# A change to a kernel

A Trainium2 kernel in Tile. Each change is traced through the code before it is run; then its result is given, and at the end why.

## The inputs

From the reference program:

~~~python
kernel_name = 'mk_decoder_postln_d2_seqx_r4_f333b7'
~~~

The reference program's inputs, by name, type and shape:

~~~text
x: float32 [4, 512, 512]
ctx_1024: float32 [4, 512, 256]
fside_BxSx2_0: float32 [4, 512, 2]
L0_attn_Wq: float32 [512, 512]
L0_attn_bq: float32 [512]
L0_attn_Wk: float32 [512, 512]
L0_attn_bk: float32 [512]
L0_attn_Wv: float32 [512, 512]
L0_attn_bv: float32 [512]
L0_attn_Wo: float32 [512, 512]
L0_attn_bo: float32 [512]
L0_xattn_Wq: float32 [128, 256]
L0_xattn_bq: float32 [128]
L0_xattn_Wk: float32 [128, 256]
L0_xattn_bk: float32 [128]
L0_ffn_down_w: float32 [512, 256]
L0_ffn_down_b: float32 [256]
L0_ffn_up_w: float32 [256, 512]
L0_ffn_up_b: float32 [512]
L0_ffn_router_w: float32 [512, 8]
L0_ffn_router_b: float32 [8]
L0_ffn_shared_w1: float32 [256, 256]
L0_ffn_shared_b1: float32 [256]
L0_ffn_shared_w2: float32 [256, 256]
L0_ffn_shared_b2: float32 [256]
L0_ffn_core_w: float32 [512, 512]
L0_ffn_core_b: float32 [512]
L0_ffn_e0_w1: float32 [256, 256]
L0_ffn_e0_b1: float32 [256]
L0_ffn_e0_w2: float32 [256, 256]
L0_ffn_e0_b2: float32 [256]
L0_ffn_e1_w1: float32 [256, 512]
L0_ffn_e1_b1: float32 [512]
L0_ffn_e1_w2: float32 [512, 256]
L0_ffn_e1_b2: float32 [256]
L0_ffn_e2_w1: float32 [256, 768]
L0_ffn_e2_b1: float32 [768]
L0_ffn_e2_w2: float32 [768, 256]
L0_ffn_e2_b2: float32 [256]
L0_ffn_e3_w1: float32 [256, 1024]
L0_ffn_e3_b1: float32 [1024]
L0_ffn_e3_w2: float32 [1024, 256]
L0_ffn_e3_b2: float32 [256]
L0_ffn_e4_w1: float32 [256, 256]
L0_ffn_e4_b1: float32 [256]
L0_ffn_e4_w2: float32 [256, 256]
L0_ffn_e4_b2: float32 [256]
L0_ffn_e5_w1: float32 [256, 512]
L0_ffn_e5_b1: float32 [512]
L0_ffn_e5_w2: float32 [512, 256]
L0_ffn_e5_b2: float32 [256]
L0_ffn_e6_w1: float32 [256, 768]
L0_ffn_e6_b1: float32 [768]
L0_ffn_e6_w2: float32 [768, 256]
L0_ffn_e6_b2: float32 [256]
L0_ffn_e7_w1: float32 [256, 1024]
L0_ffn_e7_b1: float32 [1024]
L0_ffn_e7_w2: float32 [1024, 256]
L0_ffn_e7_b2: float32 [256]
L1_attn_Wqkv: float32 [512, 3072]
L1_attn_Wo: float32 [2048, 512]
L1_xattn_Wq: float32 [512, 512]
L1_xattn_Wkv: float32 [256, 1024]
L1_xattn_Wout: float32 [512, 512]
L1_xattn_bout: float32 [512]
L1_ffn_w_gate: float32 [2048, 512]
L1_ffn_w_up: float32 [2048, 512]
L1_ffn_w_down: float32 [512, 2048]
~~~

## The kernel

This version passes the check below. Parts that the changes do not touch are left out, as marked.

~~~python
from contextlib import ExitStack
import numpy as np
import concourse.bass as bass
import concourse.tile as tile
from concourse import mybir
from concourse._compat import with_exitstack
F32 = mybir.dt.float32
BF16 = mybir.dt.bfloat16
I32 = mybir.dt.int32
AF = mybir.ActivationFunctionType
ALU = mybir.AluOpType
AX = mybir.AxisListType
PSUM = bass.MemoryType.PSUM
P = 128
B, S, F = 4, 512, 512
T = B * S
CTX = 256
L = 256
HID = [256, 512, 768, 1024, 256, 512, 768, 1024]
N_EXP = len(HID)
COST_LAMBDA = 1e-07
H1 = 16
D1 = 128
INNER = 2048
LN_EPS = 1e-05
Q_EPS = 1e-05
MASK_NEG = -2.3819763e38
ROUND = 12582912.0
TWO_PI_HI = 6.28125
TWO_PI_LO = float(np.float64(2 * np.pi) - 6.28125)
PI_IN = 3.1415925
C_ID, C_PERM, C_MASK, C_LT, C_COST, C_EVEN, C_ODD, C_FC, C_FS, C_B2W, C_ROW0, C_ROW1, C_SEL = (
    0, 128, 256, 384, 448, 456, 457, 458, 459, 460, 461, 462, 463)
C_BELOW, C_BASE = 591, 719
N_CONST = 727
ROOM, BLOCK, MORE = T, 512, 384
B_Q, B_K, B_XQ, B_XK, B_DOWN, B_E1 = 0, 4, 8, 9, 10, 12
N_HCH = sum(HID) // P
N_COLS = B_E1 + N_HCH + L // P
R_BV, R_BO, R_CORE, R_UP, R_OUT = range(5)
# ... lines 41 to 67 left out
    cos, sin = np.cos(ang), np.sin(ang)
# ... lines 69 to 71 left out
def decoder_kernel(ctx: ExitStack, tc: tile.TileContext, a: dict, out: bass.AP):
    nc = tc.nc
    wp = ctx.enter_context(tc.tile_pool(name="weights", bufs=10))
    xp = ctx.enter_context(tc.tile_pool(name="resid", bufs=1))
    cp = ctx.enter_context(tc.tile_pool(name="const", bufs=1))
    ap = ctx.enter_context(tc.tile_pool(name="act", bufs=1))
    tp = ctx.enter_context(tc.tile_pool(name="tmp", bufs=4))
    sp = ctx.enter_context(tc.tile_pool(name="small", bufs=2))
    dp = ctx.enter_context(tc.tile_pool(name="lists", bufs=1, space=bass.MemoryType.DRAM))
    pools, held = {}, ExitStack()
    def open_pools(space_of):
        held.close()
        pools.clear()
        for name, (bufs, space) in space_of.items():
            kind = {"space": PSUM} if space else {}
            pools[name] = held.enter_context(tc.tile_pool(name=name, bufs=bufs, **kind))
    WIDE = {"pp": (1, False), "ps_s": (3, True), "ps_t": (2, True), "ps_m": (3, True)}
    ctx.callback(held.close)
    V, A, G, PE = nc.vector, nc.scalar, nc.gpsimd, nc.tensor
    def act(tag, free, bufs=1, dtype=F32):
        return ap.tile([P, *free], dtype, tag=tag, name=tag, bufs=bufs)
    def tmp(dtype=F32):
        return tp.tile([P, 512], dtype, tag="tmp", name="tmp")
    def small(n, tag, bufs=2):
        return sp.tile([P, n], F32, tag=tag, name=tag, bufs=bufs)
    def prob(tag, free, bufs, dtype=F32):
        return pools["pp"].tile([P, *free], dtype, tag=tag, name=tag, bufs=bufs)
    def pss():
        return pools["ps_s"].tile([P, 512], F32, tag="s", name="ps_s")
    def pst(dtype=F32):
        if "ps_t" not in pools:
            return psm(dtype)
        return pools["ps_t"].tile([P, 512], dtype, tag="t", name="ps_t")
    def psm(dtype=F32):
        return pools["ps_m"].tile([P, 512], dtype, tag="m", name="ps_m")
    def psb():
        return pools["ps_b"].tile([P, 2, 512], F32, tag="b", name="ps_b")
    def weight(free=(2048,), dtype=F32):
        return wp.tile([P, *free], dtype, tag="w", name="w")
    def load(src, free):
        w = weight(free)
        nc.sync.dma_start(w, src)
        return w
    def rows(w):
        return w.rearrange("(k p) n -> p k n", p=P)
    def tk(t):
        return slice(t * P, (t + 1) * P)
    def cols(b):
        return slice(b * S, (b + 1) * S)
    def mm(ps, lhs, rhs):
        n = len(lhs)
        for i, (x, y) in enumerate(zip(lhs, rhs)):
            PE.matmul(ps, lhsT=x, rhs=y, start=(i == 0), stop=(i == n - 1))
    kc = cp.tile([P, N_CONST], F32, tag="kc", name="kc")
    nc.sync.dma_start(kc, a["k_cols"])
    bc = cp.tile([P, N_COLS], F32, tag="bc", name="bc")
    nc.sync.dma_start(bc, a["b_cols"])
    pos_of = cp.tile([2 * B, P], F32, tag="pos_of", name="pos_of")
    nc.sync.dma_start(pos_of, a["k_pos"])
    ident = kc[:, C_ID:C_ID + P]
    perm = kc[:, C_PERM:C_PERM + P]
    causal_mask = kc[:, C_MASK:C_MASK + P]
    identb = cp.tile([P, P], BF16, tag="identb", name="identb")
    V.tensor_copy(identb, ident)
    ones = cp.tile([P, P], F32, tag="ones", name="ones")
    G.memset(ones, 1.0)
    def bias_row(i):
        t = ap.tile([P, 512], F32, tag="bias", name="bias", bufs=2)
        nc.sync.dma_start(t, a["b_rows"][i].partition_broadcast(P))
        return t
    def load_xt(b):
        xt = act("xT", [4, S])
        nc.sync.dma_start(xt, rows(a["xT"])[:, :, cols(b)])
        return xt
    xt0 = load_xt(0)
# ... lines 147 to 152 left out
    X = []
    for t in range(T // P):
        x = xp.tile([P, F], F32, tag=f"x{t}", name=f"x{t}")
        nc.sync.dma_start(x, a["x"][tk(t), :])
        X.append(x)
    hidden_of = dp.tile([N_EXP * ROOM, L], F32, tag="hidden", name="hidden")
    result_of = dp.tile([N_EXP * ROOM, L], F32, tag="result", name="result")
    zeros = weight()
    G.memset(zeros, 0.0)
    def clear(i):
        per = N_EXP * ROOM // 16
        for x in (hidden_of, result_of):
            nc.sync.dma_start(x[i * per:(i + 1) * per, :].rearrange("(p r) n -> p (r n)", p=P), zeros)
# ... lines 166 to 168 left out
    def layernorm(b):
        mv = small(8, "mv")
        for i in range(4):
            st = sp.tile([P, 6], F32, tag="bn", name="bn")
            V.bn_stats(st, X[4 * b + i])
            V.bn_aggr(mv[:, 2 * i:2 * i + 2], st)
        rstd = small(4, "rstd")
        A.activation(rstd, mv.rearrange("p (t s) -> p t s", s=2)[:, :, 1], AF.Sqrt, bias=LN_EPS)
        V.reciprocal(rstd, rstd)
        for i in range(4):
            x = X[4 * b + i]
            V.tensor_scalar(x, x, mv[:, 2 * i:2 * i + 1], rstd[:, i:i + 1], ALU.subtract, ALU.mult)
    def transposed(b):
        xt = act("xT", [4, S])
        for k in range(4):
            pt = pst()
            for t in range(4):
                PE.transpose(pt[:, tk(t)], X[4 * b + t][:, tk(k)], ident)
            if k % 2:
                V.tensor_copy(xt[:, k, :], pt)
            else:
                A.copy(xt[:, k, :], pt)
        return xt
    def softmax_scores(q, k, causal=False):
        ps, sums, nmax = [], small(4, "sums", 3), small(4, "nmax", 3)
        for qi in range(4):
            n = (qi + 1) * P if causal else S
            s = pss()
            PE.matmul(s[:, :n], lhsT=q[:, tk(qi)], rhs=k[:, :n], start=True, stop=True)
            if causal:
                V.tensor_tensor(s[:, tk(qi)], s[:, tk(qi)], causal_mask, ALU.add)
            V.tensor_reduce(nmax[:, qi:qi + 1], s[:, :n], AX.X, ALU.max, negate=True)
            p = prob("P", [S], 8)
            A.activation(p[:, :n], s[:, :n], AF.Exp, bias=nmax[:, qi:qi + 1],
# ... lines 203 to 205 left out
    def softmax_transposed(scored, causal=False):
        ps, sums = scored
# ... lines 208 to 212 left out
        for c in range(4):
            lo = c if causal else 0
            pt = pst()
            for qi in range(lo, 4):
                PE.transpose(pt[:, tk(qi)], ps[qi][:, tk(c)], ident)
# ... lines 218 to 224 left out
    def pipelined(heads, first, second):
        held = None
        for h in heads:
            got = first(h)
            if held is not None:
                second(*held)
            held = (h, got)
        second(*held)
    def add_projection(b, lhs, rhs):
        for t in range(4):
            ps = psm()
            mm(ps, [x[:, tk(t)] for x in lhs], rhs)
            V.tensor_tensor(X[4 * b + t], X[4 * b + t], ps, ALU.add)
    def chunks(w):
        return [w[:, k, :] for k in range(w.shape[1])]
    def l0_attn(xt0):
        open_pools({"pp": (1, False), "ps_s": (4, True), "ps_t": (2, True), "ps_m": (2, True)})
        scale = 1.0 / float(np.sqrt(8.0))
        pairs = [(b, m) for b in range(B) for m in range(4)]
        st, qk, acc, soft, turned = {"xt": xt0}, {}, {}, {}, {}
        def half(i):
            return slice(64 * i, 64 * i + 64)
        def prep_values(b):
            for t in range(4):
                G.tensor_tensor(X[4 * b + t], X[4 * b + t], bo, ALU.add)
            v = prob("v", [4, F], 1)
            for t in range(4):
                ps = psm()
                mm(ps, [st["xt"][:, k, tk(t)] for k in range(4)], chunks(w_v))
                V.tensor_tensor(v[:, t, :], ps, bv, ALU.add)
            st["v"] = v
        def project(n, step):
# ... lines 257 to 262 left out
            if step == 1:
                q = prob("q", [S], 2)
                V.tensor_scalar(q, acc.pop(n), bc[:, B_Q + m:B_Q + m + 1], scale, ALU.add, ALU.mult)
                qk[n] = [q]
            if step == 3:
                k = prob("k", [S], 2)
                A.activation(k, acc.pop(n), AF.Identity, bias=bc[:, B_K + m:B_K + m + 1])
                qk[n].append(k)
        def scores(n, qi):
# ... lines 272 to 276 left out
            for i in range(2):
                PE.matmul(s[i], lhsT=q[half(i), tk(qi)], rhs=k[half(i), :], start=True, stop=True)
            for i in range(2):
                j = slice(2 * qi + i, 2 * qi + i + 1)
                V.tensor_reduce(nmax[:, j], s[i], AX.X, ALU.max, negate=True)
                p = probs[qi, i] = prob("P", [S], 12)
                A.activation(p, s[i], AF.Exp, bias=nmax[:, j], accum_out=sums[:, j])
        def normalise(n, qi):
            probs, sums, _ = soft[n]
            V.reciprocal(sums[:, 2 * qi:2 * qi + 2], sums[:, 2 * qi:2 * qi + 2])
            for i in range(2):
                p = probs[qi, i]
                V.tensor_scalar(p, p, sums[:, 2 * qi + i:2 * qi + i + 1], None, ALU.mult)
        def turn(n, qi, i):
            if (n, i) not in turned:
                turned[n, i] = prob(f"PT{i}", [4, S], 1)
            p, pt = soft[n][0][qi, i], pst()
            for c in range(4):
                PE.transpose(pt[:, tk(c)], p[:, tk(c)], ident)
            dst = turned[n, i][:, :, tk(qi)]
            src = pt.rearrange("p (c q) -> p c q", c=4)
            if i:
                A.copy(dst, src)
            else:
                V.tensor_copy(dst, src)
        def values(n):
            b, m = pairs[n]
            if m == 0:
                st["ft"] = act("attnT", [4, S])
            av = psm()
            for c in range(4):
                for i in range(2):
                    h = 2 * m + i
                    PE.matmul(av[half(i), :], lhsT=st["v"][:, c, 64 * h:64 * h + 64],
                              rhs=turned[n, i][:, c, :], start=(c == 0), stop=(c == 3))
            A.copy(st["ft"][:, m, :], av)
            del turned[n, 0], turned[n, 1], soft[n]
        N = len(pairs)
        for n in range(2):
# ... lines 316 to 323 left out
        for n, (b, m) in enumerate(pairs):
            for step in range(4):
                turn(n, step, 0)
                if n + 1 < N:
                    scores(n + 1, step)
                turn(n, step, 1)
                if n + 2 < N:
                    project(n + 2, step)
# ... lines 332 to 339 left out
            if m == 3:
                if b + 1 < B:
                    prep_values(b + 1)
                add_projection(b, chunks(st["ft"]), chunks(w_o))
                layernorm(b)
    l0_attn(xt0)
    open_pools(WIDE)
    def load_ctx(b):
        c = prob("ctx", [2, S], 1)
        nc.sync.dma_start(c, rows(a["ctxT"])[:, :, cols(b)])
        return c
    def l0_xattn(b):
        c = load_ctx(b)
        q, k = prob("q", [S], 3), prob("k", [S], 3)
        ps = psm()
        mm(ps, chunks(w_x0[:, 0]), chunks(c))
        V.tensor_scalar(q, ps, bc[:, B_XQ:B_XQ + 1], None, ALU.add)
        ps = psm()
        mm(ps, chunks(w_x0[:, 1]), chunks(c))
        A.activation(k, ps, AF.Identity, bias=bc[:, B_XK:B_XK + 1])
        scored = softmax_scores(q, k)
        xt = transposed(b)
        pts = softmax_transposed(scored)
        add_projection(b, chunks(xt), pts)
        layernorm(b)
    turns = [cp.tile([P, S], F32, tag=f"turns{i}", name="turns") for i in range(2)]
    def sine(dst, ps, freq, shift):
        x, n = tmp(), tmp()
        V.tensor_scalar(x, ps, freq, shift, ALU.mult, ALU.add)
        V.tensor_scalar(n, x, 1.0 / (2.0 * np.pi), ROUND, ALU.mult, ALU.add)
        V.tensor_scalar(n, n, ROUND, None, ALU.subtract)
        V.scalar_tensor_tensor(x, n, -TWO_PI_HI, x, ALU.mult, ALU.add)
        V.scalar_tensor_tensor(x, n, -TWO_PI_LO, x, ALU.mult, ALU.add)
        V.tensor_scalar(x, x, PI_IN, -PI_IN, ALU.min, ALU.max)
        A.activation(dst, x, AF.Sin)
    def all_angles():
        pos = ap.tile([2 * B, S], F32, tag="bias", name="pos", bufs=2)
        for b in range(B):
            nc.sync.dma_start(pos[2 * b:2 * b + 2, :], a["posT"][:, cols(b)])
        ps = psm()
        PE.matmul(ps, lhsT=pos_of, rhs=pos, start=True, stop=True)
        sine(turns[0], ps, kc[:, C_FC:C_FC + 1], float(np.pi / 2))
        sine(turns[1], ps, kc[:, C_FS:C_FS + 1], 0.0)
    def load_ffn0():
        core = load(rows(a["L0_ffn_core_w"]), (4, F))
        du = weight()
        down = du[:, :1024].rearrange("p (k n) -> p k n", k=4)
        up = du[:, 1024:].rearrange("p (k n) -> p k n", k=2)
        nc.sync.dma_start(down, rows(a["L0_ffn_down_w"]))
        nc.sync.dma_start(up, rows(a["L0_ffn_up_w"]))
        rw = cp.tile([P, 4, N_EXP], F32, tag="rw", name="rw")
        nc.sync.dma_start(rw, rows(a["L0_ffn_router_w"]))
        rb = cp.tile([P, N_EXP], F32, tag="rb", name="rb")
        nc.sync.dma_start(rb, a["L0_ffn_router_b"].partition_broadcast(P))
        return core, down, up, rw, rb
    def load_expert(e):
        name = f"L0_ffn_e{e}" if e < N_EXP else "L0_ffn_shared"
        hid = HID[e] if e < N_EXP else L
        n1, n2 = 2 * hid, hid // P * L
        if n1 + n2 <= 2048:
            w = weight()
            w1, w2 = w[:, :n1], w[:, n1:n1 + n2]
        else:
            w1, w2 = weight()[:, :n1], weight()[:, :n2]
        w1 = w1.rearrange("p (k n) -> p k n", k=2)
        w2 = w2.rearrange("p (k n) -> p k n", n=L)
        nc.sync.dma_start(w1, rows(a[name + "_w1"]))
        nc.sync.dma_start(w2, rows(a[name + "_w2"]))
        return w1, w2
    core_w, down_w, up_w, rw, rb = load_ffn0()
    order = [N_EXP, *range(N_EXP)]
    experts = {e: load_expert(e) for e in order[:2]}
    for b in range(B):
        l0_xattn(b)
    def l0_ffn():
        slots = [cp.tile([P, T // P], I32, tag=f"slot{k}", name="slot") for k in range(2)]
        share = [cp.tile([P, T // P], F32, tag=f"share{k}", name="share") for k in range(2)]
        run = cp.tile([P, N_EXP], F32, tag="run", name="run")
        counts = cp.tile([P, 12], I32, tag="counts", name="counts")
        cub, ub = bias_row(R_CORE), bias_row(R_UP)
        b_down = prob("ctx", [2, S], 1).rearrange("p k n -> p (k n)")[:, :L]
        diag, ps = tmp(), psm()
        for m in range(2):
            V.tensor_scalar(diag[:, tk(m)], ident, bc[:, B_DOWN + m:B_DOWN + m + 1], None, ALU.mult)
        PE.matmul(ps[:, :L], lhsT=ones, rhs=diag[:, :L], start=True, stop=True)
        V.tensor_copy(b_down, ps[:, :L])
        G.tensor_tensor(cub, cub, ub, ALU.add)
        G.memset(run, 0.0)
        b1g = cp.tile([P, N_HCH], F32, tag="b1g", name="b1g")
        A.activation(b1g, bc[:, B_E1:B_E1 + N_HCH], AF.Gelu)
        gh, shared = [weight(), weight()], [weight(), weight()]
        base = {e: B_E1 + sum(HID[:e]) // P for e in range(N_EXP + 1)}
        st, rt, scatters, now = {}, {}, [], {}
        def t48(m):
            return sp.tile([P, 4, N_EXP], F32, tag=f"t48_{m}", name="t48", bufs=1)
        def along(x):
            return x.unsqueeze(2).to_broadcast([P, 4, N_EXP])
        def rows_of(i):
            return gh[i // 8][:, L * (i % 8):L * (i % 8) + L]
        def hidden(b):
            xt = st["xt"] = transposed(b)
            for t in (0, 2):
                ps = psm()
                for u in range(2):
                    mm(ps[:, L * u:L * u + L], [xt[:, k, tk(t + u)] for k in range(4)], chunks(down_w))
                i = 4 * b + t
                g = gh[i // 8][:, L * (i % 8):L * (i % 8) + 2 * L]
                V.tensor_tensor(g.rearrange("p (u n) -> p u n", u=2), ps.rearrange("p (u n) -> p u n", u=2),
                                b_down.unsqueeze(1).to_broadcast([P, 2, L]), ALU.add)
                A.activation(g, g, AF.Gelu)
            gx = st["gx", b] = prob("v", [4, S], 1) if b == 2 else act("attnT", [4, S])
            A.activation(gx, xt, AF.Gelu)
        def logits(b):
            ps, lg, xt = psm(), t48(0), st["xt"]
            for t in range(4):
                mm(ps[:, 8 * t:8 * t + 8], [xt[:, k, tk(t)] for k in range(4)], chunks(rw))
            V.tensor_tensor(lg, ps[:, :32].rearrange("p (t e) -> p t e", t=4),
                            rb.unsqueeze(1).to_broadcast([P, 4, N_EXP]), ALU.add)
            V.tensor_tensor(lg, lg, kc[:, C_COST:C_COST + 8].unsqueeze(1).to_broadcast([P, 4, N_EXP]),
                            ALU.subtract)
            mx, sm = small(4, "mx", 1), small(4, "sm", 1)
            V.tensor_reduce(mx, lg, AX.X, ALU.max)
            V.tensor_tensor(lg, lg, along(mx), ALU.subtract)
            A.activation(lg, lg, AF.Exp)
            V.tensor_reduce(sm, lg, AX.X, ALU.add)
            V.reciprocal(sm, sm)
            p = t48(1)
            V.tensor_tensor(p, lg, along(sm), ALU.mult)
            above, ties = (tmp()[:, :256].rearrange("p (t e j) -> p t e j", t=4, e=8) for _ in range(2))
            pj = p.unsqueeze(2).to_broadcast([P, 4, 8, 8])
            pe = p.unsqueeze(3).to_broadcast([P, 4, 8, 8])
            lower = kc[:, C_LT:C_LT + 64].rearrange("p (e j) -> p e j", e=8)
            V.tensor_tensor(ties, pj, pe, ALU.is_equal)
            V.tensor_tensor(ties, ties, lower.unsqueeze(1).to_broadcast([P, 4, 8, 8]), ALU.mult)
            V.tensor_tensor(above, pj, pe, ALU.is_gt)
            V.tensor_tensor(above, above, ties, ALU.add)
            rank, first, second = t48(2), t48(3), t48(4)
            V.tensor_reduce(rank, above, AX.X, ALU.add)
            V.tensor_scalar(first, rank, 0.0, None, ALU.is_equal)
            V.tensor_scalar(second, rank, 1.0, None, ALU.is_equal)
            both, before = t48(5), t48(6)
            V.tensor_tensor(both, first, second, ALU.add)
            V.tensor_copy(before[:, 0, :], run)
            for t in range(3):
                V.tensor_tensor(before[:, t + 1, :], before[:, t, :], both[:, t, :], ALU.add)
            V.tensor_tensor(run, before[:, 3, :], both[:, 3, :], ALU.add)
            rt[b] = first, second, both, before
            p1, p2 = small(4, "p1", 1), small(4, "p2", 1)
            V.tensor_tensor(lg, first, p, ALU.mult)
            V.tensor_reduce(p1, lg, AX.X, ALU.add)
            V.tensor_tensor(lg, second, p, ALU.mult)
            V.tensor_reduce(p2, lg, AX.X, ALU.add)
            g1, e2 = (x[:, 4 * b:4 * b + 4] for x in share)
            V.tensor_tensor(e2, p2, p1, ALU.subtract)
            A.activation(e2, e2, AF.Exp)
            V.tensor_scalar(g1, e2, 1.0, None, ALU.add)
            V.reciprocal(g1, g1)
            V.tensor_tensor(e2, e2, g1, ALU.mult)
        def send(b):
            first, second, both, before = rt.pop(b)
            ps, place = pst(), t48(0)
            flat = [x.rearrange("p t e -> p (t e)") for x in (both, before)]
            mm(ps[:, :32], [kc[:, C_BELOW:C_BELOW + P], ones], flat)
            V.tensor_tensor(place, ps[:, :32].rearrange("p (t e) -> p t e", t=4),
                            kc[:, C_BASE:C_BASE + 8].unsqueeze(1).to_broadcast([P, 4, N_EXP]), ALU.add)
            for mask, slot in zip((first, second), slots):
                at = small(4, "at")
                V.tensor_tensor(mask, mask, place, ALU.mult)
                V.tensor_reduce(at, mask, AX.X, ALU.add)
                V.tensor_copy(slot[:, 4 * b:4 * b + 4], at)
            for i in range(4 * b, 4 * b + 4):
                for slot in slots:
                    s = G.indirect_dma_start(out=hidden_of[:], out_offset=bass.IndirectOffsetOnAxis(
                        ap=slot[:, i:i + 1], axis=0), in_=rows_of(i), in_offset=None).ins
                    for other in scatters:
                        tc.declare_no_dep(s, other, reason="every token has rows of its own")
                    scatters.append(s)
            if b == B - 1:
                ps = pst()
                PE.matmul(ps[:, :N_EXP], lhsT=ones, rhs=run, start=True, stop=True)
                each = counts.rearrange("p (n c) -> p n c", c=3)
                pairs = ps[:, :N_EXP].rearrange("p (n c) -> p n c", c=2)
                most = small(4, "most", 1)
                V.tensor_reduce(most, pairs, AX.X, ALU.max)
                V.tensor_copy(each[:, :, 0], most)
                V.tensor_copy(each[:, :, 1:3], pairs)
        def core(b):
            add_projection(b, chunks(st.pop(("gx", b))), chunks(core_w))
        def products(e, n, x, sink):
            w1, w2 = experts[e]
            nj = w2.shape[1]
            def first(j):
                c = base[e] + j
                ps = psm()
                mm(ps[:, :n], [w1[:, k, tk(j)] for k in range(2)], x)
                h, hg = prob("q", [S], 3), prob("k", [S], 3)
                A.activation(h[:, :n], ps[:, :n], AF.Gelu, bias=bc[:, c:c + 1])
                if e < N_EXP:
                    V.tensor_scalar(hg[:, :n], h[:, :n], b1g[:, c - B_E1:c - B_E1 + 1], None, ALU.subtract)
                else:
                    V.tensor_scalar(hg, h, 0.1, None, ALU.mult)
                return hg
            def second(j, hg):
                if j == 0:
                    now["o"] = [pss(), pss()]
                if e < N_EXP:
                    for t in range(n // P):
                        last = t % 2 == 1 or t == n // P - 1
                        PE.matmul(now["o"][t // 2][:, L * (t % 2):L * (t % 2) + L], lhsT=hg[:, tk(t)],
                                  rhs=w2[:, j, :], start=(j == 0 and t % 2 == 0), stop=(j == nj - 1 and last))
                else:
                    for m in range(2):
                        PE.matmul(now["o"][m], lhsT=w2[:, j, tk(m)], rhs=hg, start=(j == 0), stop=(j == nj - 1))
                if j == nj - 1:
                    sink(now["o"])
            return [(lambda j=j: first(j), lambda hg, j=j: second(j, hg)) for j in range(nj)]
        def flush():
            if "piece" in now:
                second, got = now.pop("piece")
                second(got)
        def run_pieces(pieces, between=()):
            between = dict(between)
            for i, (first, second) in enumerate(pieces):
                got = first()
                if i in between:
                    between[i]()
                flush()
                now["piece"] = second, got
        def shared_expert(b):
            x = [prob("PT", [S], 6) for _ in range(2)]
            for m in range(2):
                pt = pst()
                for t in range(4):
                    PE.transpose(pt[:, tk(t)], rows_of(4 * b + t)[:, tk(m)], ident)
                V.tensor_copy(x[m], pt)
            def sink(o):
                A.copy(shared[0][:, cols(b)], o[0])
                V.tensor_copy(shared[1][:, cols(b)], o[1])
            run_pieces(products(N_EXP, S, x, sink))
            flush()
        def fetch(e, start, n, got=None):
            got = got if got is not None else prob("ctx", [n // P, L], 1)
            at = e * ROOM + start
            d = nc.sync.dma_start(got, hidden_of[at:at + n, :].rearrange("(u p) n -> p u n", p=P)).ins
            for s in scatters:
                tc.add_manual_dep(d, s.name, mybir.DependencyInfo(
                    mybir.DependencyClass.Sync, mybir.DependencyReason.DATA), reason="rows of the list")
            return got
        def turn(got, n, x=None):
            x = x or [prob("PT", [S], 6) for _ in range(2)]
            for m in range(2):
                pt = pst()
                for t in range(n // P):
                    PE.transpose(pt[:, tk(t)], got[:, t, tk(m)], ident)
                if m:
                    V.tensor_copy(x[m][:, :n], pt[:, :n])
                else:
                    A.copy(x[m][:, :n], pt[:, :n])
            return x
        def store(e, start, n):
            def sink(o):
                for i in range((n // P + 1) // 2):
                    u = min(2, n // P - 2 * i)
                    r, w = prob("P", [S], 8), L * u
                    if i:
                        V.tensor_copy(r[:, :w], o[i][:, :w])
                    else:
                        A.copy(r[:, :w], o[i][:, :w])
                    at = e * ROOM + start + 2 * i * P
                    nc.sync.dma_start(result_of[at:at + u * P, :].rearrange("(u p) n -> p u n", p=P),
                                      r[:, :w].rearrange("p (u n) -> p u n", u=u))
            return sink
        def block(e, start, n, x, between=()):
            run_pieces(products(e, n, [y[:, :n] for y in x], store(e, start, n)), between)
        def add_every(e):
            w2 = experts[e][1]
            ps, at = pst(), base[e] - B_E1
            mm(ps[:1, :L], [b1g[:, at + i:at + i + 1] for i in range(w2.shape[1])], chunks(w2))
            V.tensor_tensor(every, every, ps[:1, :L], ALU.add)
        hidden(0)
        logits(0)
        core(0)
        hidden(1)
        send(0)
        logits(1)
        shared_expert(0)
        hidden(2)
        send(1)
        logits(2)
        core(1)
        shared_expert(1)
        hidden(3)
        send(2)
        logits(3)
        b2 = ap.tile([N_EXP + 1, L], F32, tag="bias", name="b2", bufs=2)
        nc.sync.dma_start(b2, a["b2_rows"])
        every = prob("cos", [S], 1)[:1, :L]
        ps = pst()
        PE.matmul(ps[:1, :L], lhsT=kc[:N_EXP + 1, C_B2W:C_B2W + 1], rhs=b2, start=True, stop=True)
        V.tensor_copy(every, ps[:1, :L])
        shared_expert(2)
        send(3)
        all_angles()
        experts.update((e, load_expert(e)) for e in range(1, 4))
        shared_expert(3)
        add_every(0)
        add_every(1)
        def add_bias():
            for x in X:
                G.tensor_tensor(x, x, cub, ALU.add)
        turned = {0: turn(fetch(0, 0, BLOCK), BLOCK)}
        add_bias()
        for e in range(N_EXP):
            ahead = {}
            if e + 1 < N_EXP:
                got = fetch(e + 1, 0, BLOCK)
                ahead[1] = lambda: turned.update({e + 1: turn(got, BLOCK)})
            block(e, 0, BLOCK, turned.pop(e), ahead)
            if 0 < e < N_EXP - 1:
                add_every(e + 1)
            if e % 2 == 0:
                continue
            flush()
            got = act("xT", [2, MORE // P, L])
            more = [fetch(e - 1 + i, BLOCK, MORE, got[:, i]) for i in range(2)]
            most, *count = nc.values_load_multi_w_load_instructions(counts[0:1, 3 * (e // 2):3 * (e // 2) + 3])[1]
            with tc.If(most > BLOCK):
                for i in range(2):
                    with tc.If(count[i] > BLOCK):
                        x = turn(more[i], MORE)
                        block(e - 1 + i, BLOCK, MORE, x)
                        flush()
                        with tc.If(count[i] > BLOCK + MORE):
                            for start in range(BLOCK + MORE, ROOM, MORE):
                                n = min(MORE, ROOM - start)
                                block(e - 1 + i, start, n, turn(fetch(e - 1 + i, start, n), n, x))
                                flush()
            experts.update((i, load_expert(i)) for i in range(e + 3, min(e + 5, N_EXP)))
        everyT = cp.tile([P, 2], F32, tag="everyT", name="everyT")
        for m in range(2):
            ps = pst()
            PE.matmul(ps[:, :1], lhsT=every[:, tk(m)], rhs=ones[:1, :1], start=True, stop=True)
            V.tensor_copy(everyT[:, m:m + 1], ps[:, :1])
        results = {}
        for b in range(B):
            y = results[b] = weight((4, 2, L))
            for t in range(4):
                for k in range(2):
                    G.indirect_dma_start(out=y[:, t, k, :], out_offset=None, in_=result_of[:],
                                         in_offset=bass.IndirectOffsetOnAxis(
                                             ap=slots[k][:, 4 * b + t:4 * b + t + 1], axis=0))
        core(2)
        core(3)
        def finish(b):
            y, o = results.pop(b), prob("ctx", [2, S], 1)
            for t in range(4):
                g1, g2 = (x[:, 4 * b + t:4 * b + t + 1] for x in share)
                A.activation(y[:, t, 0, :], y[:, t, 0, :], AF.Copy, scale=g1)
                V.scalar_tensor_tensor(y[:, t, 0, :], y[:, t, 1, :], g2, y[:, t, 0, :], ALU.mult, ALU.add)
            for m in range(2):
                pt = pst()
                for t in range(4):
                    PE.transpose(pt[:, tk(t)], y[:, t, 0, tk(m)], ident)
                V.scalar_tensor_tensor(o[:, m, :], pt, everyT[:, m:m + 1], shared[m][:, cols(b)],
                                       ALU.add, ALU.add)
            add_projection(b, chunks(o), chunks(up_w))
            layernorm(b)
        return finish
    finish = l0_ffn()
    def l1_attn(at_start, at_end):
        cos, sin = prob("cos", [S], 1), prob("sin", [S], 1)
        nc.sync.dma_start(cos, a["k_rope"][0])
        nc.sync.dma_start(sin, a["k_rope"][1])
        wqkv = rows(a["L1_attn_Wqkv"])
        wk = load(wqkv[:, :, 4 * F:5 * F], (4, F))
        wv = load(wqkv[:, :, 5 * F:6 * F], (4, F))
        wq, wo = [None] * 4, [None] * 4
        for of, g in ((wq, 0), (wq, 1), (wo, 0), (wq, 2), (wo, 1), (wq, 3), (wo, 2), (wo, 3)):
            src = wqkv[:, :, g * F:(g + 1) * F] if of is wq else rows(a["L1_attn_Wo"])[:, 4 * g:4 * g + 4, :]
            of[g] = load(src, (4, F))
        def rope(dst, ps, scale):
            x, y = tmp(), tmp()
            V.scalar_tensor_tensor(x, ps, scale, cos, ALU.mult, ALU.mult)
            V.scalar_tensor_tensor(y[0:64], ps[64:128], scale, sin[64:128], ALU.mult, ALU.mult)
            V.scalar_tensor_tensor(y[64:128], ps[0:64], scale, sin[0:64], ALU.mult, ALU.mult)
            G.tensor_tensor(dst, x, y, ALU.add)
        heads = [(b, h) for b in range(B) for h in range(H1)]
        st, qs, ks, ps_q, ps_sm = {}, {}, {}, {}, {}
        def prep_values(b):
            v = prob("v", [4, F], 1)
            for t in range(4):
                ps = psm()
                mm(ps, [st["xt"][:, k, tk(t)] for k in range(4)], chunks(wv))
                A.copy(v[:, t, :], ps)
            st["v"] = v
        def keys(n):
            b, h = heads[n]
            if h % 4 == 0:
                ps = psm()
                mm(ps, [wk[:, k, tk(h // 4)] for k in range(4)], chunks(st["xt"]))
                ks[b, h // 4] = prob("k", [S], 3)
                rope(ks[b, h // 4], ps, 1.0)
        def queries(n, i):
            b, h = heads[n]
            if i == 0:
                ps_q[n] = psm()
            PE.matmul(ps_q[n], lhsT=wq[h // 4][:, i, tk(h % 4)], rhs=st["xt"][:, i, :],
                      start=(i == 0), stop=(i == 3))
            if i == 3:
                qs[n] = prob("q", [S], 3)
                rope(qs[n], ps_q.pop(n), float(D1) ** -0.5)
        def scores(n, qi):
            b, h = heads[n]
# ... lines 753 to 756 left out
            s = pss()
            PE.matmul(s[:, :w], lhsT=q[:, tk(qi)], rhs=k[:, :w], start=True, stop=True)
            V.tensor_tensor(s[:, tk(qi)], s[:, tk(qi)], causal_mask, ALU.add)
            V.tensor_reduce(nmax[:, qi:qi + 1], s[:, :w], AX.X, ALU.max, negate=True)
            p = probs[qi] = prob("P", [S], 8)
            A.activation(p[:, :w], s[:, :w], AF.Exp, bias=nmax[:, qi:qi + 1],
                         accum_out=sums[:, qi:qi + 1])
        def normalise(n, qi):
            probs, sums, _ = ps_sm[n]
            p, w = probs[qi], (qi + 1) * P
            V.reciprocal(sums[:, qi:qi + 1], sums[:, qi:qi + 1])
            V.tensor_scalar(p[:, :w], p[:, :w], sums[:, qi:qi + 1], None, ALU.mult)
        def turn(n, c):
            probs = ps_sm[n][0]
            pt = pst()
            for qi in range(c, 4):
                PE.transpose(pt[:, tk(qi)], probs[qi][:, tk(c)], ident)
            sb = prob("PT", [S], 6)
            if c % 2:
                V.tensor_copy(sb[:, c * P:], pt[:, c * P:])
            else:
                A.copy(sb[:, c * P:], pt[:, c * P:])
            return sb
        def values(n, pts):
            b, h = heads[n]
            g = h // 4
            if h % 4 == 0:
                st["ft"] = act("attnT", [4, S])
            av = psm()
            for c in range(4):
# ... lines 787 to 789 left out
            if h % 4 == 3:
                add_projection(b, chunks(st["ft"]), chunks(wo[g]))
            del ps_sm[n]
        N = len(heads)
# ... lines 794 to 803 left out
        for n, (b, h) in enumerate(heads):
# ... lines 805 to 807 left out
            for i in range(4):
# ... lines 809 to 811 left out
                if n + 2 < N:
                    queries(n + 2, i)
                pts.append(turn(n, i))
                if n + 1 < N and i:
                    normalise(n + 1, qi + 1)
# ... lines 817 to 830 left out
    EARLY, MIDDLE, LATE = range(3)
    def quantized(plan, name, n, sums_at, rounds_at):
        src = rows(a[name])
        per = 2048 // n
        got = {}
        def chunk(c):
            got["w"] = load(src[:, per * c:per * (c + 1), :], (per, n))
        def half(w, i):
            return w.rearrange("p k n -> p (k n)")[:, 1024 * i:1024 * i + 1024]
        def add_up(c, i):
            if c == 0 and i == 0:
                got["part"] = small(8, "part", 1)
            V.tensor_reduce(got["part"][:, 2 * c + i:2 * c + i + 1], half(got["w"], i), AX.X, ALU.add,
                            apply_absolute_value=True)
        def scale_of():
            row = small(1, "one", 8)
            V.tensor_reduce(row, got["part"], AX.X, ALU.add)
            ps = pst()
            PE.matmul(ps[:, :1], lhsT=ones, rhs=row, start=True, stop=True)
            scale = cp.tile([P, 1], F32, tag=f"ws_{name}", name="ws")
            V.tensor_scalar(scale, ps[:, :1], 1.0 / (F * INNER), Q_EPS, ALU.mult, ALU.add)
            got["inv"] = cp.tile([P, 1], F32, tag=f"wi_{name}", name="wi")
            V.reciprocal(got["inv"], scale)
            wq = got["wq"] = [weight((2 * per, n), BF16) for _ in range(2)]
            quant[name] = chunks(wq[0]) + chunks(wq[1]), scale
        def round_off(c, i):
            w = half(got["w"], i)
            dst = half(got["wq"][c // 2][:, per * (c % 2):per * (c % 2 + 1), :], i)
            V.tensor_scalar(w, w, got["inv"], ROUND, ALU.mult, ALU.add)
            G.tensor_scalar(w, w, ROUND + 1.0, ROUND - 1.0, ALU.min, ALU.max)
            A.activation(dst, w, AF.Copy, bias=-ROUND)
        for c in range(4):
            for at, f in ((sums_at, add_up), (rounds_at, round_off)):
                plan(at + 4 * c - 2 + (c == 0 and at == sums_at), LATE, chunk, c)
                for i in range(2):
                    plan(at + 4 * c + 2 * i, LATE, f, c, i)
        plan(sums_at + 15, LATE, scale_of)
    def l1_xattn():
        even, odd = kc[:, C_EVEN:C_EVEN + 1], kc[:, C_ODD:C_ODD + 1]
        mask = (even, odd)
        one_row = (kc[:, C_ROW0:C_ROW0 + 1], kc[:, C_ROW1:C_ROW1 + 1])
        st, qk, pts, avs, kept, vv, maxes = {}, {}, {}, {}, {}, [], []
        def strip(i):
            return slice(32 * i, 32 * i + 32)
        def load_batch(b):
            own = weight((4, S))
            nc.sync.dma_start(own[:, 0:2, :], rows(a["ctxT"])[:, :, cols(b)])
            st["ctx"], st["next"] = own[:, 0:2, :], own
        def angles(b):
            for i in range(2):
                ps = psm()
                PE.matmul(ps, lhsT=kc[strip(b), C_SEL:C_SEL + P], rhs=turns[i][strip(b), :],
                          start=True, stop=True)
                A.copy(st["next"][:, 2 + i, :], ps)
            st["rope"] = st["next"][:, 2, :], st["next"][:, 3, :]
        def turn_residual(b, k):
            if k == 0:
                st["xt"] = act("xT", [4, S])
            pt = psm()
            for t in range(4):
                PE.transpose(pt[:, tk(t)], X[4 * b + t][:, tk(k)], ident)
            A.copy(st["xt"][:, k, :], pt)
            if k == 3:
                for t in range(4):
                    G.tensor_tensor(X[4 * b + t], X[4 * b + t], st["bout"], ALU.add)
        def prep_values(b, t):
            c, ps = st["ctx"], psm()
            mm(ps, [c[:, k, tk(t)] for k in range(2)], [st["wkv"][:, k, F:] for k in range(2)])
            A.copy(vv[t].rearrange("p j (u c) -> p j u c", c=16)[:, :, 0:3:2, :],
                   ps.rearrange("p (j u c) -> p j u c", u=2, c=16))
        def project_queries(M, half):
            ps, n = psm(), slice(256 * half, 256 * half + 256)
            mm(ps[:, :256], [st["wq"][:, k, tk(M % 4)] for k in range(4)],
               [st["xt"][:, k, n] for k in range(4)])
            if half == 0:
                kept["xq"] = tmp()
            A.activation(kept["xq"][:, n], ps[:, :256], AF.Copy, scale=0.25)
        def project_keys(M):
            ps, kept["xk"] = psm(), tmp()
            mm(ps, [st["wkv"][:, k, tk(M % 4)] for k in range(2)], chunks(st["ctx"]))
            A.copy(kept["xk"], ps)
        def rotate(what):
            cos, sin = st["rope"]
            x, y, ps = kept.pop("x" + what), tmp(), psm()
            PE.matmul(ps, lhsT=perm, rhs=x, start=True, stop=True)
            V.tensor_tensor(y, ps, sin, ALU.mult)
            G.tensor_tensor(x, x, cos, ALU.mult)
            kept[what] = prob(f"{what}x", [S], 1) if "ps_b" in pools else tmp()
            G.tensor_tensor(kept[what], x, y, ALU.add)
        def queries(M, par):
            q = qk["q", 2 * M + par] = prob(f"q{par}", [S], 2)
            A.activation(q, kept["q"], AF.Copy, scale=mask[par])
        def keys(M, par):
            k = qk["k", 2 * M + par] = prob(f"k{par}", [S], 2)
            V.tensor_scalar(k, kept["k"], mask[par], one_row[par], ALU.mult, ALU.add)
        def first_pass(g, qi, half, s):
            q, k = qk["q", g], qk["k", g]
            for j in range(2):
                i = 2 * half + j
                PE.matmul(s[:, j, :], lhsT=q[strip(i), tk(qi)], rhs=k[strip(i), :], start=True, stop=True)
        def row_maxes(g, qi, half, s):
            at = maxes[g % 2][:, qi, :].rearrange("p (i c) -> p i c", c=32)
            V.tensor_reduce(at[:, 2 * half:2 * half + 2, 16 * (1 - g % 2)], s, AX.X, ALU.max, negate=True)
        def turn_maxes(g):
            pt, q = psm(), qk["q", g]
            for qi in range(4):
                PE.transpose(pt[:, tk(qi)], maxes[g % 2][:, qi, :], ident)
            V.tensor_tensor(q, q, pt, ALU.add)
        def second_pass(g, c, half, s):
            q, k = qk["q", g], qk["k", g]
            for j in range(2):
                i = 2 * half + j
                PE.matmul(s[:, j, :], lhsT=k[strip(i), tk(c)], rhs=q[strip(i), :], start=True, stop=True)
        def exponentials(g, c, half, s):
            p = pts[g, c, half] = prob("PT2", [2, S], 4)
            A.activation(p, s, AF.Exp)
        def values(g, c):
            m, par = (g // 2) % 4, g % 2
            if c == 0:
                avs[g] = psm()
            for i in range(4):
                PE.matmul(avs[g][strip(i), :], lhsT=vv[c][:, 4 * m + i, 16 * par:16 * par + 32],
                          rhs=pts[g, c, i // 2][:, i % 2, :], start=(c == 0), stop=(c == 3))
        def gather(g):
            av = avs.pop(g)
            if g % 2 == 0:
                f, s = prob("feat", [S], 1), prob("sum", [S], 1)
                A.activation(f, av, AF.Copy, scale=even)
                A.activation(s, av, AF.Copy, scale=odd)
                kept["fs"] = f, s
                return
            f, s = kept["fs"]
            V.scalar_tensor_tensor(s, av, even, s, ALU.mult, ALU.add)
            V.scalar_tensor_tensor(f, av, odd, f, ALU.mult, ALU.add)
        def invert_sums():
            pt = psm()
            for qi in range(4):
                PE.transpose(pt[:, tk(qi)], kept["fs"][1][:, tk(qi)], ident)
            inv = small(32, "inv").rearrange("p (q i u) -> p q i u", q=4, u=2)
            of = pt.rearrange("p (q i u c) -> p q i u c", q=4, u=2, c=16)
            for u in range(2):
                V.reciprocal(inv[:, :, :, u], of[:, :, :, 1 - u, 0])
            kept["each"] = tmp()
            A.copy(kept["each"].rearrange("p (n c) -> p n c", c=16),
                   inv.rearrange("p q i u -> p (q i u)").unsqueeze(2).to_broadcast([P, 32, 16]))
        def normalise(M):
            m, ps = M % 4, psm()
            for qi in range(4):
                PE.transpose(ps[:, tk(qi)], kept["each"][:, tk(qi)], ident)
            if M == 0:
                ft = act("attnT", [4, S])
                kept["ft"] = chunks(ft)
                kept["spare"] = ap.tile([P, S], F32, tag="bias", name="spare", bufs=2)
            if m == 0:
                kept["ft"][0], kept["spare"] = kept["spare"], kept["ft"][0]
            V.tensor_tensor(kept["ft"][m], kept["fs"][0], ps, ALU.mult)
        def out_projection(b, t, half):
            ps, n = psm(), slice(256 * half, 256 * half + 256)
            if (t, half) == (0, 0):
                kept["out"] = list(kept["ft"])
            mm(ps[:, :256], [x[:, tk(t)] for x in kept["out"]], [st["wo"][:, k, n] for k in range(4)])
            x = X[4 * b + t][:, n]
            V.tensor_tensor(x, x, ps[:, :256], ALU.add)
            if (t, half) == (3, 1):
                layernorm(b)
        todo = {}
        def plan(step, place, f, *args):
            todo.setdefault((step, place), []).append((f, args))
# ... lines 999 to 1046 left out
        def run():
            open_pools({"pp": (1, False), "ps_b": (3, True), "ps_m": (2, True)})
            st["wo"] = load(rows(a["L1_xattn_Wout"]), (4, F))
            vv.extend(prob(f"vv{t}", [16, 48], 1) for t in range(4))
# ... lines 1051 to 1055 left out
            N = 32 * B
            for step in range(min(x for x, _ in todo), max(x for x, _ in todo) + 1):
                ahead, now, past = step + 5, step, step - 1
                for half in range(2):
# ... lines 1060 to 1088 left out
        def quantize(x, scratch, xq, s):
            V.tensor_reduce(s, x, AX.X, ALU.max, apply_absolute_value=True)
            V.tensor_scalar(s, s, 1.0 / 127.0, Q_EPS, ALU.mult, ALU.add)
            inv = small(1, "one", 8)
            V.reciprocal(inv, s)
            V.tensor_scalar(scratch, x, inv, ROUND, ALU.mult, ALU.add)
            A.activation(xq, scratch, AF.Copy, bias=-ROUND)
        def flipped(dst, src, n):
            for c in range(n // 4):
                pt = pst(BF16)
                for i in range(4):
                    PE.transpose(pt[:, tk(i)], src[:, tk(4 * c + i)], identb)
                V.tensor_copy(dst[:, 4 * c:4 * c + 4, :], pt.rearrange("p (k n) -> p k n", k=4))
# ... lines 1102 to 1169 left out
def build(arrays):
    import concourse.bacc as bacc
    nc = bacc.Bacc("TRN2", target_bir_lowering=False, num_devices=1)
    args = {k: nc.dram_tensor(f"in_{k}", v.shape, mybir.dt.from_np(v.dtype), kind="ExternalInput").ap()
            for k, v in arrays.items()}
    out = nc.dram_tensor("out_0", (T, F), F32, kind="ExternalOutput").ap()
    with tile.TileContext(nc) as tc:
        decoder_kernel(tc, args, out)
    return nc
def kernel(**inputs):
    from concourse.bass_utils import run_bass_kernel_spmd
    arrays = _layout(inputs)
    nc = build(arrays)
    r = run_bass_kernel_spmd(nc, [{f"in_{k}": v for k, v in arrays.items()}], core_ids=[0])
    return r.results[0]["out_0"].reshape(B, S, F)
~~~

## The check

Each version is built for the chip and then run in the instruction-level simulator with its race detector on. The run must end, and the outputs must be finite and agree with the reference within bounds. A version can fail by a data race, a semaphore race, a deadlock, NaN or inf, wrong values, a read of memory that it has not written, or a refusal by the build. The simulator fills memory that was never written with NaN and refuses most reads of bytes that still belong to an earlier tile. Tile gives a tile its slot at its first write; tiles of one tag take their slots in the order in which the code first writes them, while other ready work may be reordered; a deadlock over slots is found when the kernel is built.

## Change 1, to the kernel above

~~~diff
--- before.py
+++ after.py
@@ -425,8 +425,9 @@
         V.tensor_copy(b_down, ps[:, :L])
         G.tensor_tensor(cub, cub, ub, ALU.add)
         G.memset(run, 0.0)
-        b1g = cp.tile([P, N_HCH], F32, tag="b1g", name="b1g")
-        A.activation(b1g, bc[:, B_E1:B_E1 + N_HCH], AF.Gelu)
+        b1g = cp.tile([P, N_HCH + 31], F32, tag="b1g", name="b1g")
+        G.memset(b1g[:, N_HCH:], 0.0)
+        A.activation(b1g[:, :N_HCH], bc[:, B_E1:B_E1 + N_HCH], AF.Gelu)
         gh, shared = [weight(), weight()], [weight(), weight()]
         base = {e: B_E1 + sum(HID[:e]) // P for e in range(N_EXP + 1)}
         st, rt, scatters, now = {}, {}, [], {}
@@ -613,30 +614,35 @@
             run_pieces(products(e, n, [y[:, :n] for y in x], store(e, start, n)), between)
         def add_every(e):
             w2 = experts[e][1]
-            ps, at = pst(), base[e] - B_E1
-            mm(ps[:1, :L], [b1g[:, at + i:at + i + 1] for i in range(w2.shape[1])], chunks(w2))
-            V.tensor_tensor(every, every, ps[:1, :L], ALU.add)
+            ps, at, nj = pst(), base[e] - B_E1, w2.shape[1]
+            for i in range(nj):
+                r = slice(32 * (i % 4), 32 * (i % 4) + 32)
+                PE.matmul(ps[r, :L], lhsT=b1g[:, at + i:at + i + 32], rhs=w2[:, i, :],
+                          start=(i < 4), stop=(i + 4 >= nj))
+            n = 32 * min(nj, 4)
+            V.tensor_tensor(every[:n], every[:n], ps[:n, :L], ALU.add)
         hidden(0)
         logits(0)
         core(0)
         hidden(1)
         send(0)
         logits(1)
-        shared_expert(0)
         hidden(2)
         send(1)
         logits(2)
         core(1)
-        shared_expert(1)
+        shared_expert(0)
         hidden(3)
         send(2)
         logits(3)
+        shared_expert(1)
         b2 = ap.tile([N_EXP + 1, L], F32, tag="bias", name="b2", bufs=2)
         nc.sync.dma_start(b2, a["b2_rows"])
-        every = prob("cos", [S], 1)[:1, :L]
+        every = prob("cos", [S], 1)[:, :L]
+        V.memset(every, 0.0)
         ps = pst()
         PE.matmul(ps[:1, :L], lhsT=kc[:N_EXP + 1, C_B2W:C_B2W + 1], rhs=b2, start=True, stop=True)
-        V.tensor_copy(every, ps[:1, :L])
+        V.tensor_copy(every[:1], ps[:1, :L])
         shared_expert(2)
         send(3)
         all_angles()
@@ -647,21 +653,23 @@
         def add_bias():
             for x in X:
                 G.tensor_tensor(x, x, cub, ALU.add)
-        turned = {0: turn(fetch(0, 0, BLOCK), BLOCK)}
+        turned, got = {}, {0: fetch(0, 0, BLOCK)}
+        def turn_next(e):
+            if e < N_EXP:
+                turned[e] = turn(got.pop(e), BLOCK)
+                if e + 1 < N_EXP:
+                    got[e + 1] = fetch(e + 1, 0, BLOCK)
+        turn_next(0)
         add_bias()
         for e in range(N_EXP):
-            ahead = {}
-            if e + 1 < N_EXP:
-                got = fetch(e + 1, 0, BLOCK)
-                ahead[1] = lambda: turned.update({e + 1: turn(got, BLOCK)})
-            block(e, 0, BLOCK, turned.pop(e), ahead)
+            block(e, 0, BLOCK, turned.pop(e), {1: lambda: turn_next(e + 1)})
             if 0 < e < N_EXP - 1:
                 add_every(e + 1)
             if e % 2 == 0:
                 continue
             flush()
-            got = act("xT", [2, MORE // P, L])
-            more = [fetch(e - 1 + i, BLOCK, MORE, got[:, i]) for i in range(2)]
+            rest = act("xT", [2, MORE // P, L])
+            more = [fetch(e - 1 + i, BLOCK, MORE, rest[:, i]) for i in range(2)]
             most, *count = nc.values_load_multi_w_load_instructions(counts[0:1, 3 * (e // 2):3 * (e // 2) + 3])[1]
             with tc.If(most > BLOCK):
                 for i in range(2):
@@ -672,13 +680,13 @@
                         with tc.If(count[i] > BLOCK + MORE):
                             for start in range(BLOCK + MORE, ROOM, MORE):
                                 n = min(MORE, ROOM - start)
-                                block(e - 1 + i, start, n, turn(fetch(e - 1 + i, start, n), n, x))
+                                block(e - 1 + i, start, n, turn(fetch(e - 1 + i, start, n, rest[:, i]), n, x))
                                 flush()
             experts.update((i, load_expert(i)) for i in range(e + 3, min(e + 5, N_EXP)))
         everyT = cp.tile([P, 2], F32, tag="everyT", name="everyT")
         for m in range(2):
             ps = pst()
-            PE.matmul(ps[:, :1], lhsT=every[:, tk(m)], rhs=ones[:1, :1], start=True, stop=True)
+            PE.matmul(ps[:, :1], lhsT=every[:, tk(m)], rhs=kc[:, C_ROW1:C_ROW1 + 1], start=True, stop=True)
             V.tensor_copy(everyT[:, m:m + 1], ps[:, :1])
         results = {}
         for b in range(B):
@@ -689,7 +697,6 @@
                                          in_offset=bass.IndirectOffsetOnAxis(
                                              ap=slots[k][:, 4 * b + t:4 * b + t + 1], axis=0))
         core(2)
-        core(3)
         def finish(b):
             y, o = results.pop(b), prob("ctx", [2, S], 1)
             for t in range(4):
@@ -704,6 +711,8 @@
                                        ALU.add, ALU.add)
             add_projection(b, chunks(o), chunks(up_w))
             layernorm(b)
+            if b == 0:
+                core(3)
         return finish
     finish = l0_ffn()
     def l1_attn(at_start, at_end):
~~~

### Trace

1. The hunks, in order.
   - Hunk 1: `b1g` grows from `N_HCH` to `N_HCH + 31` columns. GpSimd clears the tail and the Gelu writes the head.
   - Hunk 2a: `add_every` now issues matmuls with 32 stationary columns into PSUM strips 0/32/64/96 of one `pst` tile, and adds `n` partitions into `every`.
   - Hunk 2b: `shared_expert(0)` moves after `core(1)`, and `shared_expert(1)` moves after `logits(3)`.
   - Hunk 2c: `every` becomes all 128 partitions of the `cos` tile, with a memset.
   - Hunk 3: `got` becomes a dict, and `turn_next` turns block e and at once fetches e+1 into tag `ctx` (1 buffer). The `xT` tile is renamed `rest`.
   - Hunk 4: the overflow fetch writes `rest[:, i]` instead of a `ctx` tile. The `everyT` product takes `kc[:, C_ROW1]` as moving operand.
   - Hunks 5 and 6: `core(3)` moves into `finish(0)`, after `layernorm(0)`.

2. `b1g` bounds. `sum(HID)` is 5120, so `N_HCH` = 40 and the tile has 71 columns. The values of `at` are 0, 2, 6, 12, 20, 22, 26, 32. The last slice is e=7, i=7: `b1g[:, 39:71]`, which ends exactly at the tile's end. Columns 0..39 come from the Gelu and 40..70 from the memset, so no read is unwritten. The growth is 124 bytes per partition. The single-column uses in `products` stay within 0..39.

3. PSUM groups in `add_every`. Does one `start` wipe another strip's partial sum?
   - nj=2: i=0,1 go to strips 0 and 32, both start and stop, n=64.
   - nj=4: four strips, each start and stop, n=128.
   - nj=6: i=0..3 start; i=2,3 stop since 6>=6; i=4,5 accumulate into strips 0 and 32 and stop.
   - nj=8: i=4..7 close strips 0..96.
   The Trainium skill's PSUM page says a first matmul clears bits in the whole bank only over the 32-partition quadrants it writes, and that groups in different quadrants are independent. Each strip is exactly one quadrant. All share one row tile (K=128), so the row-tile collision does not arise. The vector read covers `ps[:n]`, and every strip in it was written in columns 0..255.

4. Operand rules there. `lhsT` is [128,32], `rhs` is [128,256], and the output is 32 partitions starting at 32j, which is a legal column tile. `V.tensor_tensor(every[:n], every[:n], ps[:n, :L], ALU.add)` has one PSUM input and one SBUF input, both from partition 0.

5. Meaning of the strips. Row 32j of strip j receives column `at+i` times chunk i. Rows 32j+1..32j+31 receive neighbouring columns: finite but unwanted. Are they dropped? The filter is `rhs=kc[:, C_ROW1:C_ROW1 + 1]`, whose contents are in `_constants`, partly left out. The printed use bounds it: `keys` computes `k*mask[par] + one_row[par]`, and `row_maxes` places the negated maxima at column `16 * (1 - g % 2)` of each 32. For odd g that is column 0, so `one_row[1]` must hold 1 at rows 0, 32, 64 and 96. The name and the separate `C_EVEN` column point to a single row per strip. With it `everyT` sums rows 0, 32, 64 and 96, the intended total.

6. The base row. `V.memset(every, 0.0)` covers [128,256]. `V.tensor_copy(every[:1], ps[:1, :L])` then puts the b2 sum in row 0, which the filter counts once. Rows that nj=2 leaves alone keep zeros or earlier sums. Both matmuls `lhsT=every[:, tk(m)]` read only columns 0..255, all written. Tile orders memset, copy and adds through their common bytes. `add_every` still covers 0, 1, then e+1 for e=1..6, so each expert once.

7. Moved shared experts and weight slots. First writes of tag `w` were gh0, shared0, shared1, gh1; now they are gh0, gh1, shared0, shared1. With `core_w`, `du`, shared-expert weights and expert 0 that is 8 of 10 in both orders. Loads of experts 1..3 need 5 slots. Two are free, gh0 is freed by `send(1)` and `shared_expert(1)`, both still earlier in the code. The remaining releases come from `shared_expert(3)`, which issues no DMA that would sit behind the waiting loads. No new cycle appears.

8. Single-buffer tags under the reorder. `t48_3`..`t48_6` need `send(b)` before `logits(b+1)`: the order send(0), logits(1), send(1), logits(2), send(2), logits(3) holds. `attnT`: gx1 is consumed by `core(1)`, still before `hidden(3)` writes gx3. gx2 is in tag `v`. `xT` is re-used only after its logits reads. `shared_expert(0)` reads gh[0] while `hidden(2)` writes gh[1], different tiles.

9. The prefetch, by hand.
   - `fetch(0)` fills `ctx`. `turn_next(0)` pops it, transposes it, then writes `got[1]` into the same slot, whose earlier readers are already emitted.
   - Iteration 0: nj=2, so piece index 1 exists. `turn_next(1)` turns `got[1]` and fetches 2.
   - Iteration 3: `turn_next(4)` turns 4 and fetches 5, so `ctx` is held while the If runs.
   - Iteration 6: `turn_next(7)` turns 7 with no fetch. Iteration 7: `turn_next(8)` does nothing.
   The lambda reads `e` in the same iteration, so late binding is harmless. `flush` holds pieces only. Rows are ordered by the manual dependency on every scatter, which `fetch` keeps.

10. Can the held `ctx` slot deadlock inside the If? The old inner fetch took a `ctx` tile; now it takes `rest[:, i]`. Starts are 896, 1280, 1664, with n = 384 each, so [P,3,256] matches exactly. `rest[:, 0]` was already read by `turn(more[0], MORE)`, and `rest[:, 1]` is untouched while i=0. The write after read is tracked by Tile. PT use stays at two for the block ahead plus the reused `x`. The question closes on `fetch(e - 1 + i, start, n, rest[:, i])`.

11. Delayed `core(3)`. It keeps gx3 (`attnT`) and `core_w` until `finish(0)`. The call sites of `finish` are in left-out lines. X of batch 0 needs `finish(0)` before batch 0 is transposed, hence before `values` writes `attnT`. X[12..15] gets its core term ahead of `finish(3)`'s layernorm provided `finish(0)` comes first; the residual additions otherwise commute.

12. Slots around it. At `l1_attn`, `w` holds y0..y3, shared 2, `du`, `core_w` = 8. `wk` and `wv` take the last two, and `wq[0]` waits for `finish(0)`, which frees `core_w` and y0. That needs no load behind it: `finish` and `core` issue no DMA. After it `wq[0]` and `wq[1]` fit, the same state as before the change. `queries` on head 0 needs xt, so it follows `finish(0)` anyway.

13. Weighing. No certain fault was found. The riskiest new access is the `everyT` product over all 128 rows of `every`, closed by `rhs=kc[:, C_ROW1:C_ROW1 + 1]` as `keys` and the name suggest it looks. Next is the longer hold of `core_w`, closed by `finish(0)` having no load of its own. Residual risk lies in the left-out constants and call sites. The forecast is that the version passes.

Verdict before the run: it passes the check (chance of passing: 85 in 100).

### Result

The version passed the check.

## Why change 1 passed

A near version deadlocked:

~~~text
DeadlockException: Deadlock detected!
Tile cos_7206 (needed by I-7208, InstDMACopy from kernel.py::720) is waiting for a slot of tag 'cos' (without tag= or offset=, a tile's tag is its name) of pool 'pp' (bufs=1); all of that tag's slots are held by cos_3804.
Tile xT_4767 (needed by I-4768, InstDMACopy from kernel.py::584) is waiting for a slot of tag 'xT' (without tag= or offset=, a tile's tag is its name) of pool 'act' (bufs=1); all of that tag's slots are held by xT_4126.
[cut]
~~~

From that version to this one:

~~~diff
--- before.py
+++ after.py
@@ -681,5 +681,5 @@
                             for start in range(BLOCK + MORE, ROOM, MORE):
                                 n = min(MORE, ROOM - start)
-                                block(e - 1 + i, start, n, turn(fetch(e - 1 + i, start, n), n, x))
+                                block(e - 1 + i, start, n, turn(fetch(e - 1 + i, start, n, rest[:, i]), n, x))
                                 flush()
             experts.update((i, load_expert(i)) for i in range(e + 3, min(e + 5, N_EXP)))
~~~

The change could most easily have broken in the overflow branch. Inside each of blocks 0 to 5, `turn_next` turns list e+1 and at once executes `got[e + 1] = fetch(e + 1, 0, BLOCK)` with its own e, so list e+2 sits in tag `ctx`, which has one buffer. After blocks 1, 3 and 5 that tile is still waiting for its reader, the `turn` in the next block, which the code places after `with tc.If(most > BLOCK)`.

A fetch inside the If that asked for a new `ctx` tile would wait for a reader that comes later and whose `PT` and `ps_t` tiles take their slots behind those first written inside the If: a cycle. The passing line avoids it with `fetch(e - 1 + i, start, n, rest[:, i])`, which writes [P, 3, L] for n = 384 into storage already held for this pair.

The near version differs only in that argument. The printed part of its message names two waits: `xT_4767` for the slot held by `xT_4126`, and `cos_7206` for `cos_3804`. The `ctx` wait is likely in the part cut off; the two printed ones fit a stop at an early If, with the next `rest` and the later rope table stuck behind it.

The kernel before the change had the same `ctx` fetch, but `ahead[1]` had turned the only prefetched list before the If, so the slot could be freed. The rule, one slot per buffer of a tag, comes from the message.

The trace in hindsight. Step 10 decided it: it asked whether the held `ctx` slot can deadlock inside the If, and closed that on the very line in which the near version differs. Step 9 had set up the fact, that `ctx` is held while the If runs. Step 5 rested on a guess about `C_ROW1` in the left-out constants, and steps 11 and 12 on left-out call sites of `finish`. The pass supports those readings in the simulator: values agreed and the build found no slot cycle. It settles nothing about the chip.

To carry over. When a prefetch into a tag with one buffer is moved earlier, so that its tile stays unread across a conditional block, check every fetch inside that block for a request on the same tag.
